# A change to a kernel

A Trainium2 kernel in raw Bass. Each change is traced through the code before it is run; then its result is given, and at the end why.

## The inputs

From the reference program:

~~~python
kernel_name = 'mk_prb_d1_jaxref_r8_b2efb3'
~~~

The reference program's inputs, by name, type and shape:

~~~text
L0_attn_x: float32 [8, 1024, 128]
L0_attn_ln_w: float32 [128]
L0_attn_ln_b: float32 [128]
L0_attn_W_in: float32 [772, 128]
L0_attn_conv_w: float32 [512, 4]
L0_attn_conv_b: float32 [512]
L0_attn_dt_bias: float32 [4]
L0_attn_A_log: float32 [4]
L0_attn_D: float32 [4]
L0_attn_rms_w: float32 [256]
L0_attn_W_out: float32 [128, 256]
L0_ffn_kernel_router_DE: float32 [128, 8]
L0_ffn_kernel_gating_EDF: float32 [8, 128, 256]
L0_ffn_kernel_up_EDF: float32 [8, 128, 256]
L0_ffn_kernel_down_EFD: float32 [8, 256, 128]
~~~

## The kernel

This version passes the check below. Parts that the changes do not touch are left out, as marked.

~~~python
from contextlib import ExitStack
import concourse.bass as bass
from concourse import mybir
F32 = mybir.dt.float32
F32R = mybir.dt.float32r
BF16 = mybir.dt.bfloat16
I32 = mybir.dt.int32
ALU = mybir.AluOpType
ACT = mybir.ActivationFunctionType
AX = mybir.AxisListType.X
P = 128
NB, SEQ, D = 8, 1024, 128
NT = NB * SEQ // P
NH, HD = 4, 64
DI = NH * HD
NS = 128
CONV = DI + 2 * NS
TAPS = 4
PADW = 4
SW = SEQ + PADW
GT = 512
GC = GT // P
NG = NB * SEQ // GT
SC = SEQ // P
NCT = CONV // P
NAT = NCT + DI // P
XT0, BT, CT, ZT0 = 0, 2, 3, 4
ORDER = (BT, CT, XT0, XT0 + 1, ZT0, ZT0 + 1)
HALO = TAPS - 1
E, F = 8, 256
K = 2
ROUTE = E + NH
PS = 2 * P
TP = K * NT + E
MP = TP // 2
ROW = D + 4
R = 4
U = 8
TURN0, TURN1 = 1, MP // U
EPS = 1e-5
EXP_FLOOR = -104.0
MASKED = -1.0e30
def program(nc, x, ln_w, ln_b, w_in_t, w_dt, conv_w, conv_b, dt_bias, a_log, d_skip, rms_w, w_out_t,
            router, gate_w, up_w, down_w, out):
    ctx = ExitStack()
    with ctx:
        def sb(name, shape, dt=F32):
            return ctx.enter_context(nc.sbuf_tensor(name, shape, dt))
        def sem(name):
            return ctx.enter_context(nc.semaphore(name))
        bank = [ctx.enter_context(nc.psum_tensor(f"bank{i}", [P, 512], F32)) for i in range(8)]
        slots_d = nc.dram_tensor("slots_d", (MP * PS, ROW), F32, kind="Internal").ap()
        moe_d = nc.dram_tensor("moe_d", (K * NT * P, D), F32, kind="Internal").ap()
        cs_d = nc.dram_tensor("cs_d", (2, NT * NH * P), F32, kind="Internal").ap()
        ncs_d = nc.dram_tensor("ncs_d", (2 * NH, NT, P), F32, kind="Internal").ap()
        x_sb = sb("x_sb", [P, NT, D])
# ... lines 57 to 63 left out
        wo_sb = sb("wo_sb", [P, 2, D])
        rdt_w = sb("rdt_w", [P, ROUTE])
        ident = sb("ident", [P, P])
        upper = sb("upper", [P, P])
        ones = sb("ones", [P, P])
# ... lines 69 to 76 left out
        lnw_c, lnb_c, cb_c, ds_c, rms_c = (cols[:, 0:1], cols[:, 1:2], cols[:, 2:6], cols[:, 6:8], cols[:, 8:10])
# ... lines 78 to 84 left out
        mean, var, r1, q_in, sq2, r12, nm, t_a, t_b, ssq, nmr1 = (tok[:, i, :] for i in range(11))
# ... lines 86 to 100 left out
        y_sb = sb("y_sb", [P, 2, DI])
        yd_sb = sb("yd_sb", [P, DI])
        yg = sb("yg", [P, 2, DI])
        sq = sb("sq", [P, 2, DI])
# ... lines 105 to 112 left out
        meta_st = sb("meta_st", [P, U, K, 2])
        w_ln = act[:, 0:DI + CONV]
        w_raw, wo_raw = act[:, 2048:2816], act[:, 2816:3072].rearrange("p (j d) -> p j d", j=2)
        proj = raw[:, 0:NCT * (HALO + GT)].rearrange("p (i n) -> p i n", i=NCT)
# ... lines 117 to 168 left out
            "proj_ps", "proj_done", "halo_done", "tap0_done", "taps_done", "silu_done", "gate_silu"))
        (dd_done, l_done, front_done, m_done, xdt_done, xde_done, mid_done, yo_done, y_done, keep_done,
         state_done, yt_done, skip_done, gate_done, sq_done, o_done, o_kept, row_done, xn_done) = (sem(n) for n in (
            "dd_done", "l_done", "front_done", "m_done", "xdt_done", "xde_done", "mid_done", "yo_done",
            "y_done", "keep_done", "state_done", "yt_done", "skip_done", "gate_done", "sq_done", "o_done", "o_kept",
            "row_done", "xn_done"))
        (xt_done, xts_done, gu_done, silu_m, h_done, ht_done, hts_done, id_done, out_done, ym_done) = (
            sem(n) for n in ("xt_done", "xts_done", "gu_done", "silu_m", "h_done", "ht_done", "hts_done", "id_done",
                             "out_done", "ym_done"))
        gu_hi_done, gu_lo_done, xhi_done, meta_done = (sem(n) for n in ("gu_hi_done", "gu_lo_done", "xhi_done", "meta_done"))
        ms_done, rms_sq, rms_done, resid_done, place_free, total_done = (sem(n) for n in (
            "ms_done", "rms_sq", "rms_done", "resid_done", "place_free", "total_done"))
        def by_head(t):
            return t.rearrange("p (h c) -> p h c", h=NH)
        def tile_ix(nn):
            return bass.ds(nn, 1)
        def per_head(t, nn):
            return t[:, tile_ix(nn), :].rearrange("p a h -> p (a h)").unsqueeze(2).broadcast_to([P, NH, HD])
        block = ctx.enter_context(nc.Block())
        def over_sequences(eng, body):
            body(0)
            with eng.Fori(1, NB - 1) as b:
                body(b)
            body(NB - 1)
        def over_pairs(eng, stages, beside=(), begin=None):
            def turn(m, checked):
                for r in range(U):
                    if begin and r % R == 0:
                        begin(m, r // R)
                    for fn, lag in stages:
                        if not checked or 0 <= m * U + r - lag < MP:
                            fn(m + (r - lag) // U, (r - lag) % U)
                    if not isinstance(m, int) or TURN0 - 1 <= m < TURN1:
                        for fn in beside:
                            fn(m - TURN0 + 1, r)
# ... lines 204 to 207 left out
            with eng.Fori(TURN0, TURN1) as m:
                turn(m, False)
            for m in range(TURN1, -(-(MP + max(lags)) // U)):
                turn(m, True)
        def nth(m, r):
            return m * (U // R) + r // R
        def is_first(m):
            return isinstance(m, int) and m <= 0
        def is_last(b):
            return isinstance(b, int) and b == NB - 1
        def group_act(g):
            return act[:, (g % 2) * NAT * GT:(g % 2 + 1) * NAT * GT].rearrange("p (t n) -> p t n", n=GT)
        def in_group(j):
            return slice((j % GC) * P, (j % GC + 1) * P)
        @block.sync
        def _(sp):
            for i in range(8):
                sp.dma_start(x_sb[:, 8 * i:8 * i + 8, :], x[:, 8 * i:8 * i + 8, :]).then_inc(ld_x[i], 16)
            for dst, src in ((cols[:, 0:1], ln_w), (cols[:, 1:2], ln_b), (cols[:, 2:6], conv_b), (cols[:, 6:8], d_skip),
                             (cols[:, 8:10], rms_w), (w_raw, w_in_t), (wdt_sb[:, :], w_dt), (rdt_w[:, 0:E], router),
# ... lines 228 to 246 left out
            def dd_loads(b):
                for i in range(SC // 2):
                    if not (is_first(b) and i < 2):
                        sp.wait_ge(dd_done, b * SC + 2 * i - 2)
                    n = b * SC + 2 * i
                    sp.dma_start(dd_l[0:8, i % 2, :, :].bitcast(F32), ncs_d[:, bass.ds(n, 2), :])\
                        .then_inc(ld_dd[i % 2], 16)
                    sp.dma_start(dd_r[8:10, i % 2, :].bitcast(F32), cs_d[:, bass.ds(n * NH * P, 2 * NH * P)])\
                        .then_inc(ld_dd[i % 2], 16)
            over_sequences(sp, dd_loads)
            def gate_up_load(dst, e, n, signal):
                for g, w in enumerate((gate_w, up_w)):
                    sp.dma_start(dst.rearrange("p (e g f) -> p e g f", e=n, g=2)[:, :, g, :],
                                 w[e:e + n].rearrange("e d f -> d e f")).then_inc(signal, 16)
# ... lines 261 to 269 left out
            def slot_load(m, r):
                if not (is_first(m) and r < R):
                    sp.wait_ge(meta_done, m * U + r - R + 1)
                sp.dma_start(rows[:, r % R, :, :], slots_d[bass.ds((m * U + r) * PS, PS), :]
                             .rearrange("(c p) v -> p c v", c=2)).then_inc(ld_slot[r % R], 16)
            def load_again(m, r):
                sp.wait_ge(place_free, m * U + r + 1)
                sp.dma_start(x_again[r % R], x[:, tile_ix(m * U + r), :].rearrange("p a d -> p (a d)"))\
                    .then_inc(ld_again[r % R], 16)
# ... lines 279 to 287 left out
            for k in range(8):
                sp.wait_ge(total_done, k + 1)
                sp.dma_start(out[:, 8 * k:8 * k + 8, :], x_sb[:, 8 * k:8 * k + 8, :]).then_inc(st_out, 16)
            sp.wait_ge(st_out, 16 * 8)
        @block.gpsimd
        def _(pool):
            n = [0]
            def chain(ins):
                n[0] += 1
                ins.then_inc(pool_chain, 1)
                pool.wait_ge(pool_chain, n[0])
# ... lines 299 to 322 left out
            chain(pool.iota(tokid, pattern=[[1, NT]], base=0, channel_multiplier=NT))
            pool.tensor_copy(ident_b[:, :], ident[:, :]).then_inc(consts, 1)
            pool.wait_ge(ld_w, 16 * 12)
            nc.gpsimd.tensor_tensor(rdt_w[:, E:ROUTE], wdt_sb[:, :], lnw_c.broadcast_to([P, NH]), ALU.mult)\
                .then_inc(wdt_done, 1)
            nc.gpsimd.tensor_tensor(lnb_b[:, :], ones[:, :], lnb_c.broadcast_to([P, P]), ALU.mult).then_inc(lnb_done, 1)
            nc.gpsimd.tensor_tensor(w_ln, w_raw, lnw_c.broadcast_to([P, DI + CONV]), ALU.mult).then_inc(w_ln_done, 1)
            seg = te[8].rearrange("p t e -> p (t e)").rearrange("p (e t) -> p e t", e=E)
            chain(pool.memset(seg, 1.0))
            pool.memset(seg[:, :, 0:1], 0.0).then_inc(seg_done, 1)
            def low_part(it, u):
                g = it * 2 + u
                c = bass.ds(it * SW + PADW + u * GT, GT)
                pool.wait_ge(a_hi, g + 1)
                nc.gpsimd.tensor_tensor(xw_lo[:, c], xt_g[u], xw_hi[:, c].bitcast(F32), ALU.subtract).then_inc(a_lo, 1)
# ... lines 338 to 345 left out
            def inputs_to_end(nn, u):
                pool.wait_ge(xdt_done, nn + 1)
                nc.gpsimd.tensor_tensor(by_head(xde[:, u, :]), by_head(xdt[:, u, :]), per_head(e_end, nn),
                                        ALU.mult).then_inc(xde_done, 1)
            def prepare_ids(b, j):
                nn, r = b * SC + j, j % R
                if not (is_first(b) and j < R):
                    pool.wait_ge(slots_done, 1)
                    pool.wait_ge(scat[r], 16 * K * (b * 2 + j // R))
                nc.gpsimd.tensor_copy(rows[:, r, :, D:D + 2],
                                      meta[:, tile_ix(nn), :, :].rearrange("p a k v -> p (a k) v")).then_inc(row_done, 1)
                nc.gpsimd.tensor_copy(slot_st[:, r, :],
                                      slot_i[:, tile_ix(nn), :].rearrange("p a k -> p (a k)")).then_inc(row_done, 1)
            def prepare_rows(b, j):
                nn, r = b * SC + j, j % R
                pool.wait_ge(xn_done, nn + 1)
                pool.sem_inc(scatters, 1)
                nc.gpsimd.tensor_copy(rows[:, r, 1, 0:D], rows[:, r, 0, 0:D]).then_inc(row_done, 1)
                pool.wait_ge(row_done, 3 * (nn + 1))
                pool.sem_inc(scatters, 1)
            def scatter(r, c):
                nc.gpsimd.indirect_dma_start(
                    out=slots_d, out_offset=bass.IndirectOffsetOnAxis(ap=slot_st[:, r, c:c + 1], axis=0),
                    in_=rows[:, r, c, :], in_offset=None).then_inc(scat[r], 16)
# ... lines 370 to 384 left out
            def moe_scatter(m, r):
                pool.wait_ge(id_done, m * U + r + 1)
                pool.wait_ge(ym_done, m * U + r + 1)
                pool.sem_inc(scatters, 1)
                for c in range(2):
                    nc.gpsimd.indirect_dma_start(
                        out=moe_d, out_offset=bass.IndirectOffsetOnAxis(ap=slot_st[:, r, c:c + 1], axis=0),
                        in_=ym[r % R][:, c * D:(c + 1) * D], in_offset=None,
                        bounds_check=K * NT * P - 1, oob_is_err=False).then_inc(st_moe[r % R], 16)
            over_pairs(pool, [(moe_scatter, 0)])
        @block.scalar
        def _(act_e):
            A = nc.scalar.activation
            n = [0]
            def chain(ins):
                n[0] += 1
                ins.then_inc(act_chain, 1)
                act_e.wait_ge(act_chain, n[0])
# ... lines 403 to 406 left out
            def group(it):
                for u in range(2):
                    g = it * 2 + u
                    act_e.wait_ge(a_tp, g + 1)
                    if not is_first(it):
                        act_e.wait_ge(a_rt, g - 1)
                        act_e.wait_ge(a_lo, g - 1)
                    A(xt_g[u], bank[u][:, :], ACT.Copy).then_inc(a_xt, 1)
                    act_e.wait_ge(sq_q, 1)
                    act_e.wait_ge(a_xt, g + 1)
                    A(xw_hi[:, bass.ds(it * SW + PADW + u * GT, GT)], xt_g[u], ACT.Copy).then_inc(a_hi, 1)
            group(0)
            with act_e.Fori(1, NB) as it:
# ... lines 420 to 422 left out
            act_e.wait_ge(w_ln_done, 1)
            A(w_hi[:, :], w_ln, ACT.Copy).then_inc(w_hi_done, 1)
            for i in range(2):
                A(wo_sb[:, i, :], wo_raw[:, i, :], ACT.Copy, scale=rms_c[:, i:i + 1]).then_inc(w_hi_done, 1)
            act_e.wait_ge(dabs, 1)
            A(th[2], th[1], ACT.Exp, scale=-1.0).then_inc(dexp, 1)
# ... lines 429 to 433 left out
            def keep_proj(g6, i, par):
                act_e.wait_ge(proj_ps, g6 + i + 1)
                t = ORDER[i]
                A(proj[:, t, HALO:] if t < NCT else group_act(par)[:, t, :], bank[0][:, :], ACT.Identity,
                  bias=proj_b[:, t:t + 1]).then_inc(proj_done, 1)
            def tap0(g6, i, par):
                act_e.wait_ge(proj_done, g6 + i + 1)
                t = ORDER[i]
                A(group_act(par)[:, t, :], proj[:, t, HALO:], ACT.Identity, bias=cb_c[:, t:t + 1],
                  scale=taps[:, t, HALO:]).then_inc(tap0_done, 1)
            def halo(g, par, pair):
                t = slice(BT, CT + 1) if pair == 0 else slice(XT0, XT0 + 2)
                src = proj[:, t, GT:] if par else xw_hi[:, 0:HALO].bitcast(F32).unsqueeze(1).broadcast_to([P, 2, HALO])
                A(proj[:, t, 0:HALO], src, ACT.Copy).then_inc(halo_done, 1)
                act_e.wait_ge(halo_done, g * 2 + pair + 1)
            def silu(g, par):
                A(warm[:, 2:3], warm[:, 0:1], ACT.Silu)
                act_e.wait_ge(taps_done, (g + 1) * NCT * HALO)
                act_e.wait_ge(proj_done, (g + 1) * NAT)
                conv, gate = (act[:, (par * NAT + t) * GT:(par * NAT + t + n) * GT]
                              for t, n in ((0, NCT), (NCT, NAT - NCT)))
                tiles = conv.rearrange("p (t n) -> p t n", t=NCT)
                A(tiles[:, :, 0:P], tiles[:, :, 0:P], ACT.Silu).then_inc(silu_done, 1)
                A(tiles[:, :, P:], tiles[:, :, P:], ACT.Silu).then_inc(silu_done, 1)
                A(gate, gate, ACT.Silu).then_inc(gate_silu, 1)
                A(warm[:, 1:2], warm[:, 0:1], ACT.Exp)
            def decays(nn, u):
                act_e.wait_ge(dd_done, nn + 1)
                A(l_sb[:, u, :], bank[2][:, :], ACT.Exp).then_inc(l_done, 1)
# ... lines 463 to 478 left out
            A(tv[7], tv[6], ACT.Exp).then_inc(dp_exp, 1)
            act_e.wait_ge(norm_done, 2)
            act_e.wait_ge(st_zero, 16 * 8)
            act_e.wait_ge(slots_done, 1)
            tap0(NAT, 0, 1)
            def row(nn, r, uses):
                act_e.wait_ge(norm_done, 2)
                if uses is not None:
                    act_e.wait_ge(scat[r], 16 * K * uses)
                t = tile_ix(nn)
                A(rows[:, r, 0, 0:D], x_sb[:, t, :].rearrange("p a d -> p (a d)"), ACT.Identity,
                  bias=nmr1[:, t], scale=r1[:, t]).then_inc(xn_done, 1)
            def keep_out(nn):
                act_e.wait_ge(norm_done, 2)
                act_e.wait_ge(o_done, nn + 1)
                act_e.wait_ge(xn_done, nn + 1)
                A(x_sb[:, tile_ix(nn), :].rearrange("p a d -> p (a d)"), bank[7][:, 0:D], ACT.Copy)
                A(ssq[:, tile_ix(nn)], bank[7][:, D:D + 1], ACT.Copy).then_inc(o_kept, 1)
            def square(nn, u):
                act_e.wait_ge(gate_done, nn + 1)
                A(sq[:, u, :], yg[:, u, :], ACT.Square).then_inc(sq_done, 1)
            def sequence(b):
                first, last = is_first(b), is_last(b)
                for j in range(SC):
                    nn, q, g = b * SC + j, j % GC, j // GC
                    more = not (last and g == 1)
                    nxt, g6 = b * 2 + g + 1, (b * 2 + g + 1) * NAT
                    if q < 3 and not (first and j < 4):
                        keep_out(nn - 4)
                    if q < 3:
                        decays(nn + 1, (j + 1) % 2)
                    for c in {2: (j, j + 1), 3: ()}.get(q, (j,)):
                        row(b * SC + c, c % R, None if first and c < R else b * 2 + c // R)
                    if more and q == 0:
                        halo(nxt, 1 - g, 1)
                        keep_proj(g6, 1, 1 - g)
                        if not (first and j < 1):
                            act_e.wait_ge(mid_done, nn)
                        tap0(g6, 1, 1 - g)
                    if more and q == 1:
                        keep_proj(g6, 3, 1 - g)
                    if more and q == 2:
                        keep_proj(g6, 5, 1 - g)
                    if not (first and j < 2):
                        square(nn - 2, j % 2)
                    if more and q == 0:
                        keep_proj(g6, 2, 1 - g)
                    if more and q == 1:
                        tap0(g6, 2, 1 - g)
                        tap0(g6, 3, 1 - g)
                        keep_proj(g6, 4, 1 - g)
                    if q == 2:
                        if not last:
                            act_e.wait_ge(taps_done, nxt * NCT * HALO + 2 * HALO)
                            halo(nxt + 1, g, 0)
                            keep_proj(g6 + NAT, 0, g)
                            act_e.wait_ge(front_done, nn + 2)
                            tap0(g6 + NAT, 0, g)
                        if more:
                            act_e.wait_ge(m_done, nn + 1)
                            decays(nn + 2, j % 2)
                        if not (first and j < 4):
                            keep_out(nn - 3)
                        if more:
                            silu(nxt, 1 - g)
                    if last and g == 1 and q:
                        weights_high(q - 1)
            def weights_high(i):
                if i < 3:
                    act_e.wait_ge(ld_moe_w, 32)
                else:
                    act_e.wait_ge(ld_moe_w2, 48)
                A(gu_hi[:, i * 1024:(i + 1) * 1024], gu_raw[i], ACT.Copy).then_inc(gu_hi_done, 1)
            over_sequences(act_e, sequence)
            weights_high(3)
            keep_out(NT - 4)
            keep_out(NT - 3)
            for n_ in (NT - 2, NT - 1):
                square(n_, n_ % 2)
            for n_ in (NT - 2, NT - 1):
                keep_out(n_)
            act_e.wait_ge(ms_done, 1)
            A(t_b, t_a, ACT.Sqrt).then_inc(rms_sq, 1)
            def silu_pair(m, r):
                act_e.wait_ge(gu_done, m * U + r + 1)
                for c in range(2):
                    a = A(l_sb[:, r % 2, c * F:(c + 1) * F], bank[2 + 2 * (r % 2) + c][:, 0:F], ACT.Silu)
                a.then_inc(silu_m, 1)
            def hidden_keep(m, r):
                act_e.wait_ge(ht_done, m * U + r + 1)
                A(ht[r % 2], bank[6][:, :], ACT.Copy).then_inc(hts_done, 1)
            def y_keep(m, r):
                if not (is_first(m) and r < R):
                    act_e.wait_ge(st_moe[r % R], 16 * 2 * nth(m, r))
                act_e.wait_ge(out_done, m * U + r + 1)
                A(ym[r % R], bank[1 + 6 * (r % 2)][:, 0:2 * D], ACT.Copy).then_inc(ym_done, 1)
            def residual(m, r):
                act_e.wait_ge(rms_done, 1)
                act_e.wait_ge(ld_again[r % R], 16 * (nth(m, r) + 1))
                t = tile_ix(m * U + r)
                A(x_again[r % R], x_again[r % R], ACT.Identity, bias=nmr1[:, t], scale=r12[:, t])\
                    .then_inc(resid_done, 1)
            over_pairs(act_e, [(y_keep, 6), (silu_pair, 2), (hidden_keep, 4)], [residual])
        @block.tensor
        def _(pe):
            mm = nc.tensor.matmul
            def turn_x(it, u):
                g = it * 2 + u
                if not is_first(it):
                    pe.wait_ge(a_xt, g - 1)
                pe.wait_ge(a_xn, g * 4 + 4)
                for i in range(4):
                    tp = nc.tensor.transpose(bank[u][:, i * P:(i + 1) * P], xn2[u][:, i * P:(i + 1) * P], ident[:, :])
                tp.then_inc(a_tp, 1)
            def route(it, u):
                g = it * 2 + u
                pe.wait_ge(a_xt, g + 1)
                if not is_first(it):
                    pe.wait_ge(a_rs, g - 1)
                for i in range(4):
                    rt = mm(bank[4 + u][:, i * ROUTE:(i + 1) * ROUTE], xt_g[u][:, i * P:(i + 1) * P], rdt_w[:, :],
                            start=True, stop=True)
                rt.then_inc(a_rt, 1)
# ... lines 602 to 604 left out
            pe.wait_ge(lnb_done, 1)
            mm(bank[7][:, 0:NH], lnb_b[:, :], wdt_sb[:, :], start=True, stop=True)
            for t in range(NAT):
                c = slice(DI + t * P, DI + (t + 1) * P) if t < NCT else slice((t - NCT) * P, (t - NCT + 1) * P)
                m = mm(bank[7][:, NH + t:NH + t + 1], w_raw[:, c], lnb_c, start=True, stop=True)
            m.then_inc(dtb_ps, 1)
            pe.wait_ge(wdt_done, 1)
# ... lines 612 to 620 left out
            adt = th[4].rearrange("p t h -> p (t h)")
            mm(bank[7][:, 0:256], upper[:, :], adt, start=True, stop=True)
            mm(bank[7][:, 256:512], ones[:, :], adt, start=True, stop=True).then_inc(cs_ps, 1)
            pe.wait_ge(cs_copied, 2)
            csf = cs_sb[:, :, :].rearrange("p t h -> p (t h)")
            nc.tensor.transpose(bank[6][:, 0:P], csf[:, 0:P], ident[:, :])
            nc.tensor.transpose(bank[6][:, P:2 * P], csf[:, P:2 * P], ident[:, :]).then_inc(csT_ps, 1)
            pe.wait_ge(wdve_done, 5)
            pe.wait_ge(w_hi_done, 3)
# ... lines 630 to 632 left out
            def project(b, half, g6, i):
                if not (isinstance(g6, int) and g6 + i < 1):
                    pe.wait_ge(proj_done, g6 + i)
                t = ORDER[i]
                c = slice(DI + t * P, DI + (t + 1) * P) if t < NCT else slice((t - NCT) * P, (t - NCT + 1) * P)
                for a, (w, v) in enumerate(((w_hi, xw_hi), (w_hi, xw_lo), (w_lo, xw_hi))):
                    m = mm(bank[0][:, :], w[:, c], v[:, bass.ds(b * SW + PADW + half * GT, GT)], start=(a == 0),
                           stop=(a == 2))
                m.then_inc(proj_ps, 1)
            def exponents(b, j):
                nn, pr, o = b * SC + j, (j // 2) % 2, j % 2
                pe.wait_ge(ld_dd[pr], 32 * (b * 2 + j // 4 + 1))
                if not (is_first(b) and j < 1):
                    pe.wait_ge(l_done, nn)
                mm(bank[2][:, :], dd_l[:, pr, o, :], dd_r[:, pr, o * NH * P:(o + 1) * NH * P], start=True, stop=False)
                mm(bank[2][:, :], ident_b[:, :], mask_b[:, :].unsqueeze(1).broadcast_to([P, NH, P]),
                   start=False, stop=True).then_inc(dd_done, 1)
            def front(b, j):
                if j % GC < 2:
                    pe.wait_ge(silu_done, (b * 2 + j // GC) * 2 + j % GC + 1)
                ab, cs, fb = group_act(j // GC), in_group(j), bank[3 + j % 2]
                mm(fb[:, 0:P], ab[:, BT, cs], ab[:, CT, cs], start=True, stop=True)
                for i, t in enumerate((XT0, XT0 + 1, BT)):
                    tp = nc.tensor.transpose(fb[:, (i + 1) * P:(i + 2) * P], ab[:, t, cs], ident[:, :])
                tp.then_inc(front_done, 1)
            def middle(b, j):
                nn, u = b * SC + j, j % 2
                if is_first(b) and j < 1:
                    pe.wait_ge(m_done, 1)
                else:
                    pe.wait_ge(y_done, nn)
                    if j % GC == 0:
                        pe.wait_ge(m_done, nn + 1)
                pe.wait_ge(xde_done, nn + 1)
                for h in range(NH):
                    mm(bank[5][:, h * HD:(h + 1) * HD], m_sb[:, u, h * P:(h + 1) * P],
                       xdt[:, u, h * HD:(h + 1) * HD], start=True, stop=True)
                if j:
                    mm(bank[5][:, DI:2 * DI], group_act(j // GC)[:, CT, in_group(j)], state[:, :], start=True, stop=True)
                mm(bank[6][:, 0:DI], b_sb[:, u, :], xde[:, u, :], start=True, stop=True).then_inc(mid_done, 1)
            def turn_y(nn, u, early):
                pe.wait_ge(y_done, nn + 1)
                if not early:
                    pe.wait_ge(skip_done, nn)
                for c in range(2):
                    tp = nc.tensor.transpose(bank[1][:, c * P:(c + 1) * P], y_sb[:, u, c * P:(c + 1) * P], ident[:, :])
                tp.then_inc(yt_done, 1)
            def project_out(nn, u, early):
                pe.wait_ge(sq_done, nn + 1)
                if not early:
                    pe.wait_ge(o_kept, nn)
                for c in range(2):
                    mm(bank[7][:, 0:D], yg[:, u, c * P:(c + 1) * P], wo_sb[:, c, :], start=(c == 0), stop=(c == 1))
                for c in range(2):
                    m = mm(bank[7][:, D:D + 1], sq[:, u, c * P:(c + 1) * P], ones[:, 0:1], start=(c == 0),
                           stop=(c == 1))
                m.then_inc(o_done, 1)
            pe.wait_ge(e_done, 2)
            pe.wait_ge(csp_done, 4)
            for i in range(NAT):
                project(0, 0, 0, i)
            pe.wait_ge(oh_done, 1)
            ohf = oh_b.rearrange("p t e -> p e t")
            mm(bank[4][:, :], strict_b[:, :], ohf, start=True, stop=True)
            mm(bank[5][:, :], ones_b[:, :], ohf, start=True, stop=True).then_inc(rank_ps, 1)
            exponents(0, 0)
            front(0, 0)
            project(0, 1, NAT, 0)
            pe.wait_ge(slots_done, 1)
            def sequence(b):
                first, last = is_first(b), is_last(b)
                for j in range(SC):
                    nn, q, g = b * SC + j, j % GC, j // GC
                    ahead = not (last and j == SC - 1)
                    more = not (last and g == 1) and q < 3
                    nxt = (b if g == 0 else b + 1), 1 - g, (b * 2 + g + 1) * NAT
                    if q < 3:
                        exponents(b, j + 1)
                    if more and q == 0:
                        project(*nxt, 1)
                    if q < 3:
                        front(b, j + 1)
                    if more and q:
                        project(*nxt, 2 * q + 1)
                    if not (first and j < 3):
                        project_out(nn - 3, (j - 3) % 2, first and j < 4)
                    if q == 2 and not (last and g == 1):
                        exponents(b, j + 2)
                    if q == 2 and not last:
                        project(b + 1, g, (b * 2 + g + 2) * NAT, 0)
                    middle(b, j)
                    if not (first and j < 1):
                        turn_y(nn - 1, (j - 1) % 2, first and j < 2)
                    if ahead and q == 3:
                        front(b, j + 1)
                    if more and q < 2:
                        project(*nxt, 2 * q + 2)
            over_sequences(pe, sequence)
            project_out(NT - 3, (NT - 3) % 2, False)
            turn_y(NT - 1, (NT - 1) % 2, False)
            project_out(NT - 2, (NT - 2) % 2, False)
            project_out(NT - 1, (NT - 1) % 2, False)
            pe.wait_ge(o_kept, NT)
            pe.wait_ge(gu_lo_done, 1)
            pe.wait_ge(eid_done, 1)
            experts = {}
            def read_experts(m, half):
                for i in range(3 if half == 0 else 1):
                    n = m * 2 + half - i
                    if not isinstance(m, int) or 0 <= n < MP // R:
                        _, experts[half - i] = nc.values_load_multi_w_load_instructions(
                            eid[0:1, bass.ds(n * (2 * R), 2 * R)], engines=[nc.tensor.engine], min_val=0,
                            max_val=E - 1, skip_runtime_bounds_check_because="counts of bases passed, at most E - 1")
            def experts_of(r, lag):
                now = (r + lag) % U
                i = now - lag
                return experts[i // R][2 * (i % R):2 * (i % R) + 2]
            def gate_up(m, r):
                ex = experts_of(r, 2)
                pe.wait_ge(xts_done, m * U + r + 1)
                if not (is_first(m) and r < 2):
                    pe.wait_ge(h_done, m * U + r - 1)
                for c in range(2):
                    for a, (xs, w) in enumerate(((x_hi, gu_hi), (x_hi, gu_lo), (x_lo, gu_hi))):
                        gu = mm(bank[2 + 2 * (r % 2) + c][:, :], xs[:, r % 2, c * P:(c + 1) * P],
                                w[:, bass.ds(ex[c] * (2 * F), 2 * F)], start=(a == 0), stop=(a == 2))
                gu.then_inc(gu_done, 1)
            def turn_x(m, r):
                pe.wait_ge(ld_slot[r % R], 16 * (nth(m, r) + 1))
                if not (is_first(m) and r < 1):
                    pe.wait_ge(xts_done, m * U + r)
                for c in range(2):
                    tp = nc.tensor.transpose(bank[0][:, c * P:(c + 1) * P], rows[:, r % R, c, 0:D], ident[:, :])
                tp.then_inc(xt_done, 1)
            def turn_h(m, r):
                pe.wait_ge(h_done, m * U + r + 1)
                if not (is_first(m) and r < 1):
                    pe.wait_ge(hts_done, m * U + r)
                for i in range(4):
                    tp = nc.tensor.transpose(bank[6][:, i * P:(i + 1) * P], hid[r % 4][:, i * P:(i + 1) * P],
                                             ident[:, :])
                tp.then_inc(ht_done, 1)
            def down(m, r):
                ex = experts_of(r, 5)
                pe.wait_ge(hts_done, m * U + r + 1)
                if not (is_first(m) and r < 2):
                    pe.wait_ge(ym_done, m * U + r - 1)
                for c in range(2):
                    for f in range(2):
                        o = mm(bank[1 + 6 * (r % 2)][:, c * D:(c + 1) * D], ht[r % 2][:, (2 * c + f) * P:(2 * c + f + 1) * P],
                               dn_sb[:, bass.ds(ex[c] * (2 * D) + f * D, D)], start=(f == 0), stop=(f == 1))
                o.then_inc(out_done, 1)
            over_pairs(pe, [(gate_up, 2), (turn_x, 0), (turn_h, 4), (down, 5)], begin=read_experts)
        @block.vector
        def _(dve):
            V = nc.vector
            n = [0]
            def chain(ins):
                n[0] += 1
                ins.then_inc(dve_chain, 1)
                dve.wait_ge(dve_chain, n[0])
# ... lines 794 to 821 left out
            def norm_group(it, u):
                g = it * 2 + u
                if not is_first(it):
                    dve.wait_ge(a_tp, g - 1)
                for i in range(4):
                    t = bass.ds(it * 8 + u * 4 + i, 1)
                    V.tensor_scalar(xn2[u][:, i * P:(i + 1) * P], x_sb[:, t, :].rearrange("p a d -> p (a d)"),
                                    nm[:, t], r12[:, t], ALU.add, ALU.mult).then_inc(a_xn, 1)
            norm_group(0, 0)
            norm_group(0, 1)
            def routes_kept(it, u):
                g = it * 2 + u
                dve.wait_ge(a_rt, g + 1)
                V.tensor_copy(route_sb[:, bass.ds(g * 4, 4), :],
                              bank[4 + u][:, 0:4 * ROUTE].rearrange("p (t c) -> p t c", c=ROUTE)).then_inc(a_rs, 1)
# ... lines 837 to 846 left out
            def over_tok(c):
                return c.unsqueeze(1).broadcast_to([P, NT, NH])
# ... lines 849 to 888 left out
            hi, lo, nhi, nlo = (csp[:, i, :, :] for i in range(4))
            V.tensor_copy(hi, tp).then_inc(csp_done, 1)
            dve.wait_ge(csp_done, 1)
            V.tensor_tensor(lo, tp, hi.bitcast(F32), ALU.subtract).then_inc(csp_done, 1)
            dve.wait_ge(csp_done, 2)
            V.tensor_scalar(nhi, hi.bitcast(F32), -1.0, None, ALU.mult).then_inc(csp_done, 1)
            V.tensor_scalar(nlo, lo.bitcast(F32), -1.0, None, ALU.mult).then_inc(csp_done, 1)
            def other_taps(g, par, lo, hi):
                for n_ in range(lo, hi):
                    i, k = divmod(n_, HALO)
                    t = ORDER[i]
                    if k:
                        dve.wait_ge(taps_done, g * NCT * HALO + n_)
                    else:
                        dve.wait_ge(tap0_done, g * NCT + i + 1)
                    V.scalar_tensor_tensor(out=group_act(par)[:, t, :], in0=proj[:, t, k:k + GT],
                                           scalar=taps[:, t, k:k + 1], in1=group_act(par)[:, t, :],
                                           op0=ALU.mult, op1=ALU.add).then_inc(taps_done, 1)
            def over_e(c):
                return c.unsqueeze(2).broadcast_to([P, NT, E])
            def over_t(c):
                return c.unsqueeze(1).broadcast_to([P, NT, E])
# ... lines 911 to 945 left out
            chain(V.memset(base[:, 0:1], 0.0))
            chain(V.tensor_tensor_scan(base[:, 1:E], ones[:, 0:E - 1], ntl[:, 0:E - 1], 0.0, ALU.mult, ALU.add))
            chain(V.tensor_scalar(base_s, base, float(P), None, ALU.mult))
            by_expert = place.rearrange("p (e t) -> p e t", e=E)
# ... lines 950 to 960 left out
            dve.wait_ge(e_done, 3)
            def by_token(b, j, fill):
                nn, u = b * SC + j, j % 2
                fb = bank[3 + u]
                dve.wait_ge(front_done, nn + 1)
                steps = dt6[:, tile_ix(nn), :].rearrange("p a h -> p (a h)").unsqueeze(2).broadcast_to([P, NH + 2, HD])
                V.tensor_tensor(xb[:, u, :].rearrange("p (h c) -> p h c", c=HD),
                                fb[:, P:4 * P].rearrange("p (h c) -> p h c", c=HD), steps, ALU.mult).then_inc(xdt_done, 1)
                fill()
                dve.wait_ge(l_done, nn + 1)
                V.tensor_tensor(m_sb[:, u, :].rearrange("p (h l) -> p h l", h=NH),
                                l_sb[:, u, :].rearrange("p (h l) -> p h l", h=NH),
                                fb[:, 0:P].unsqueeze(1).broadcast_to([P, NH, P]), ALU.mult).then_inc(m_done, 1)
            def outputs(b, j):
                nn, u, later = b * SC + j, j % 2, b * (SC - 1) + j
                dve.wait_ge(mid_done, nn + 1)
                if j:
                    if not (is_first(b) and j == 1):
                        dve.wait_ge(y_done, nn)
                    V.tensor_tensor(by_head(yo_sb[:, :]), by_head(bank[5][:, DI:2 * DI]), per_head(e_cs, nn),
                                    ALU.mult).then_inc(yo_done, 1)
                    dve.wait_ge(keep_done, later)
                    V.tensor_tensor(state[:, :], state_k[:, :], bank[6][:, 0:DI], ALU.add).then_inc(state_done, 1)
                    dve.wait_ge(yo_done, later)
                    V.tensor_tensor(y_sb[:, u, :], yo_sb[:, :], bank[5][:, 0:DI], ALU.add).then_inc(y_done, 1)
                else:
                    V.tensor_copy(state[:, :], bank[6][:, 0:DI]).then_inc(state_done, 1)
                    V.tensor_copy(y_sb[:, u, :], bank[5][:, 0:DI]).then_inc(y_done, 1)
            def pair_experts():
                chain(V.memset(eid_f[0:1, :], 0.0))
                for e in range(1, E):
                    chain(V.scalar_tensor_tensor(out=eid_f[0:1, :], in0=iota_f[0:1, :], scalar=base[0:1, e:e + 1],
                                                 in1=eid_f[0:1, :], op0=ALU.is_ge, op1=ALU.add))
                V.tensor_copy(eid[:, :], eid_f[0:1, :]).then_inc(eid_done, 1)
            def skip(nn, j):
                ab, cs = group_act(j // GC), in_group(j)
                dve.wait_ge(yt_done, nn + 1)
                if not (isinstance(nn, int) and nn < 1):
                    dve.wait_ge(gate_done, nn)
                for c in range(2):
                    sk = V.scalar_tensor_tensor(out=yd_sb[:, c * P:(c + 1) * P], in0=ab[:, XT0 + c, cs],
                                                scalar=ds_c[:, c:c + 1], in1=bank[1][:, c * P:(c + 1) * P],
                                                op0=ALU.mult, op1=ALU.add)
                sk.then_inc(skip_done, 1)
            def gate(nn, j, group):
                ab, cs, u = group_act(j // GC), in_group(j), j % 2
                dve.wait_ge(skip_done, nn + 1)
                if j % GC == 0:
                    dve.wait_ge(gate_silu, group + 1)
                V.tensor_tensor(yg[:, u, :].rearrange("p (c l) -> p c l", c=2),
                                yd_sb[:, :].rearrange("p (c l) -> p c l", c=2), ab[:, ZT0:ZT0 + 2, cs],
                                ALU.mult).then_inc(gate_done, 1)
            FILL = (((0, 0), (0, 0), (0, 0), (3, 5)),
                    ((5, 6), (0, 0), (6, 7), (7, 8)),
                    ((8, 10), (10, 11), (11, 12), (0, 0)),
                    ((0, 0), (0, 1), (1, 2), (2, 3)))
            by_token(0, 0, lambda: None)
            other_taps(1, 1, 0, HALO)
            def sequence(b):
                first, last = is_first(b), is_last(b)
                for j in range(SC):
                    nn, q, g = b * SC + j, j % GC, j // GC
                    def fill(place):
                        if q == 3 and not last:
                            other_taps(b * 2 + g + 2, g, *FILL[q][place])
                        if q < 3 and not (last and g == 1):
                            other_taps(b * 2 + g + 1, 1 - g, *FILL[q][place])
                    if q:
                        outputs(b, j - 1)
                    if not (first and j < 2):
                        skip(nn - 2, (j - 2) % SC)
                    fill(0)
                    if not (first and j < 2):
                        gate(nn - 2, (j - 2) % SC, b * 2 + (j - 2) // GC)
                    fill(1)
                    if q == 3:
                        outputs(b, j)
                    if not (last and j == SC - 1):
                        by_token(b, j + 1, lambda: fill(2))
                    fill(3)
                    if first and j == 3:
                        pair_experts()
                    if last and g == 1 and q:
                        weights_low(q - 1)
            def weights_low(i):
                dve.wait_ge(gu_hi_done, i + 1)
                c = slice(i * 1024, (i + 1) * 1024)
                w = V.tensor_tensor(gu_lo[:, c], gu_raw[i], gu_hi[:, c].bitcast(F32), ALU.subtract)
                if i == 3:
                    w.then_inc(gu_lo_done, 1)
            over_sequences(dve, sequence)
            for n_ in (NT - 2, NT - 1):
                skip(n_, n_ % SC)
                gate(n_, n_ % SC, NG - 1)
            weights_low(3)
            dve.wait_ge(o_kept, NT)
            V.tensor_scalar(t_a, ssq, 1.0 / DI, EPS, ALU.mult, ALU.add).then_inc(ms_done, 1)
            dve.wait_ge(rms_sq, 1)
            chain(V.reciprocal(var, t_b))
# ... lines 1060 to 1062 left out
            def x_keep(m, r):
                dve.wait_ge(xt_done, m * U + r + 1)
                V.tensor_copy(x_hi[:, r % 2, :], bank[0][:, 0:PS]).then_inc(xhi_done, 1)
                dve.wait_ge(xhi_done, m * U + r + 1)
                V.tensor_tensor(x_lo[:, r % 2, :], bank[0][:, 0:PS], x_hi[:, r % 2, :].bitcast(F32), ALU.subtract)\
                    .then_inc(xts_done, 1)
                V.tensor_copy(meta_st[:, r, :, :], rows[:, r % R, :, D:D + 2]).then_inc(meta_done, 1)
            def hidden(m, r):
                dve.wait_ge(silu_m, m * U + r + 1)
                dve.wait_ge(meta_done, m * U + r + 1)
                for c in range(2):
                    h = V.scalar_tensor_tensor(out=hid[r % 4][:, c * F:(c + 1) * F],
                                               in0=l_sb[:, r % 2, c * F:(c + 1) * F],
                                               scalar=meta_st[:, r, c, 1:2],
                                               in1=bank[2 + 2 * (r % 2) + c][:, F:2 * F], op0=ALU.mult, op1=ALU.mult)
                h.then_inc(h_done, 1)
            def destination(m, r):
                if not is_first(m):
                    dve.wait_ge(st_moe[r % R], 16 * 2 * (nth(m, r) - 1))
                V.tensor_copy(slot_st[:, r, :], meta_st[:, r, :, 0]).then_inc(id_done, 1)
            def residual(m, r):
                dve.wait_ge(resid_done, m * U + r + 1)
                t = tile_ix(m * U + r)
                xt = x_sb[:, t, :].rearrange("p a d -> p (a d)")
                V.scalar_tensor_tensor(out=xt, in0=xt, scalar=var[:, t], in1=x_again[r % R], op0=ALU.mult,
                                       op1=ALU.add).then_inc(place_free, 1)
            over_pairs(dve, [(x_keep, 0), (hidden, 2), (destination, 3)], [residual])
            dve.wait_ge(place_free, NT + R)
            for k in range(8):
                xk = x_sb[:, 8 * k:8 * k + 8, :]
                dve.wait_ge(ld_sum[k][0], 16)
                chain(V.tensor_tensor(xk, xk, y_ch[k][0], ALU.add))
                dve.wait_ge(ld_sum[k][1], 16)
                V.tensor_tensor(xk, xk, y_ch[k][1], ALU.add).then_inc(total_done, 1)
def kernel(**inputs):
# ... lines 1098 to 1123 left out
    for name, v in arrays.items():
        v = np.ascontiguousarray(v)
        feeds[f"in_{name}"] = v
        args.append(nc.dram_tensor(f"in_{name}", v.shape, mybir.dt.from_np(v.dtype), kind="ExternalInput").ap())
    args.append(nc.dram_tensor("out_0", (P, NT, D), F32, kind="ExternalOutput").ap())
# ... lines 1129 to 1133 left out
~~~

## The check

Each version is built for the chip and then run in the instruction-level simulator with its race detector on. The run must end, and the outputs must be finite and agree with the reference within bounds. A version can fail by a data race, a semaphore race, a deadlock, NaN or inf, wrong values, a read of memory that it has not written, or a refusal by the build. The simulator fills memory that was never written with NaN and refuses most reads of bytes that still belong to an earlier tile.

## Change 1, to the kernel above

~~~diff
--- before.py
+++ after.py
@@ -178,6 +178,7 @@
         gu_hi_done, gu_lo_done, xhi_done, meta_done = (sem(n) for n in ("gu_hi_done", "gu_lo_done", "xhi_done", "meta_done"))
         ms_done, rms_sq, rms_done, resid_done, place_free, total_done = (sem(n) for n in (
             "ms_done", "rms_sq", "rms_done", "resid_done", "place_free", "total_done"))
+        out_ps = [bank[7][:, u * 2 * P:u * 2 * P + D + 1] for u in range(2)]
         def by_head(t):
             return t.rearrange("p (h c) -> p h c", h=NH)
         def tile_ix(nn):
@@ -488,12 +489,12 @@
                 t = tile_ix(nn)
                 A(rows[:, r, 0, 0:D], x_sb[:, t, :].rearrange("p a d -> p (a d)"), ACT.Identity,
                   bias=nmr1[:, t], scale=r1[:, t]).then_inc(xn_done, 1)
-            def keep_out(nn):
+            def keep_out(nn, u):
                 act_e.wait_ge(norm_done, 2)
                 act_e.wait_ge(o_done, nn + 1)
                 act_e.wait_ge(xn_done, nn + 1)
-                A(x_sb[:, tile_ix(nn), :].rearrange("p a d -> p (a d)"), bank[7][:, 0:D], ACT.Copy)
-                A(ssq[:, tile_ix(nn)], bank[7][:, D:D + 1], ACT.Copy).then_inc(o_kept, 1)
+                A(x_sb[:, tile_ix(nn), :].rearrange("p a d -> p (a d)"), out_ps[u][:, 0:D], ACT.Copy)
+                A(ssq[:, tile_ix(nn)], out_ps[u][:, D:D + 1], ACT.Copy).then_inc(o_kept, 1)
             def square(nn, u):
                 act_e.wait_ge(gate_done, nn + 1)
                 A(sq[:, u, :], yg[:, u, :], ACT.Square).then_inc(sq_done, 1)
@@ -504,7 +505,7 @@
                     more = not (last and g == 1)
                     nxt, g6 = b * 2 + g + 1, (b * 2 + g + 1) * NAT
                     if q < 3 and not (first and j < 4):
-                        keep_out(nn - 4)
+                        keep_out(nn - 4, j % 2)
                     if q < 3:
                         decays(nn + 1, (j + 1) % 2)
                     for c in {2: (j, j + 1), 3: ()}.get(q, (j,)):
@@ -521,6 +522,8 @@
                         keep_proj(g6, 5, 1 - g)
                     if not (first and j < 2):
                         square(nn - 2, j % 2)
+                    if q == 3 and not (first and j < 4):
+                        keep_out(nn - 4, j % 2)
                     if more and q == 0:
                         keep_proj(g6, 2, 1 - g)
                     if more and q == 1:
@@ -537,8 +540,6 @@
                         if more:
                             act_e.wait_ge(m_done, nn + 1)
                             decays(nn + 2, j % 2)
-                        if not (first and j < 4):
-                            keep_out(nn - 3)
                         if more:
                             silu(nxt, 1 - g)
                     if last and g == 1 and q:
@@ -551,12 +552,12 @@
                 A(gu_hi[:, i * 1024:(i + 1) * 1024], gu_raw[i], ACT.Copy).then_inc(gu_hi_done, 1)
             over_sequences(act_e, sequence)
             weights_high(3)
-            keep_out(NT - 4)
-            keep_out(NT - 3)
+            keep_out(NT - 4, 0)
+            keep_out(NT - 3, 1)
             for n_ in (NT - 2, NT - 1):
                 square(n_, n_ % 2)
             for n_ in (NT - 2, NT - 1):
-                keep_out(n_)
+                keep_out(n_, n_ % 2)
             act_e.wait_ge(ms_done, 1)
             A(t_b, t_a, ACT.Sqrt).then_inc(rms_sq, 1)
             def silu_pair(m, r):
@@ -680,11 +681,11 @@
             def project_out(nn, u, early):
                 pe.wait_ge(sq_done, nn + 1)
                 if not early:
-                    pe.wait_ge(o_kept, nn)
+                    pe.wait_ge(o_kept, nn - 1)
                 for c in range(2):
-                    mm(bank[7][:, 0:D], yg[:, u, c * P:(c + 1) * P], wo_sb[:, c, :], start=(c == 0), stop=(c == 1))
+                    mm(out_ps[u][:, 0:D], yg[:, u, c * P:(c + 1) * P], wo_sb[:, c, :], start=(c == 0), stop=(c == 1))
                 for c in range(2):
-                    m = mm(bank[7][:, D:D + 1], sq[:, u, c * P:(c + 1) * P], ones[:, 0:1], start=(c == 0),
+                    m = mm(out_ps[u][:, D:D + 1], sq[:, u, c * P:(c + 1) * P], ones[:, 0:1], start=(c == 0),
                            stop=(c == 1))
                 m.then_inc(o_done, 1)
             pe.wait_ge(e_done, 2)
@@ -715,7 +716,7 @@
                     if more and q:
                         project(*nxt, 2 * q + 1)
                     if not (first and j < 3):
-                        project_out(nn - 3, (j - 3) % 2, first and j < 4)
+                        project_out(nn - 3, (j - 3) % 2, first and j < 5)
                     if q == 2 and not (last and g == 1):
                         exponents(b, j + 2)
                     if q == 2 and not last:
~~~

### Trace

1. Hunks in order.
- Names: `out_ps` becomes two views of `bank[7]`, columns `u * 256` to `u * 256 + 129`.
- `keep_out(nn, u)`: ScalarE reads `out_ps[u]` in place of `bank[7][:, 0:D+1]`. The waits on `norm_done`, `o_done` and `xn_done` are unchanged.
- `sequence` on ScalarE: `keep_out(nn - 4, j % 2)` for q < 3. A new call of the same form comes after `square` at q == 3. The extra `keep_out(nn - 3)` at q == 2 goes.
- Tail: `keep_out` gains parities 0, 1 and `n_ % 2`.
- `project_out`: TensorE writes `out_ps[u]`, and its wait falls from `o_kept >= nn` to `o_kept >= nn - 1`.
- `sequence` on TensorE: `early` widens from `j < 4` to `j < 5`.

2. Are the views legal and disjoint? View 0 covers columns 0 to 128 and view 1 covers 256 to 384, out of 512 fp32 columns. Each is [128, 129] fp32 and lies inside one 2 KiB bank. TensorE writes PSUM in fp32 and ScalarE reads it, both of which are legal. Disjoint columns do not make disjoint banks, though: both views are bank 7, across all four quadrants.

3. Is every token tile kept once and in order? In the first sequence, j = 4, 5, 6, 7 keep tiles 0, 1, 2, 3, the last by the q == 3 line. For b = 1, j = 0 to 7 (nn = 8 to 15) keep 4 to 11. In the last sequence, nn = 63 keeps 59, and the tail keeps 60, 61, 62, 63. That is 64 increments of `o_kept`, which meets `pe.wait_ge(o_kept, NT)`.

4. Do the parities agree? `project_out(nn - 3, (j - 3) % 2, ...)` uses the parity of its tile, since SC = 8 is even. `keep_out(nn - 4, j % 2)` also uses the parity of its tile. In the tail, 60 gives 0 and 61 gives 1. The reader and writer name the same half.

5. Can the moved call deadlock? At q == 3, ScalarE step nn needs `o_done >= nn - 3`, from `project_out(nn - 4)` at TensorE step nn - 1. At TensorE step nn, `project_out(nn - 3)` needs `sq_done >= nn - 2` and `o_kept >= nn - 4`. These come from `square(nn - 3)` and `keep_out(nn - 5)`, both at ScalarE step nn - 1. For nn = 7, ScalarE needs TensorE step 6, and TensorE step 7 needs ScalarE step 6. Each dependency points to an earlier step, so there is no cycle here.

6. Is a half overwritten before it is read? `project_out(2)` at j = 5 waits `o_kept >= 1`, so `keep_out(0)` has finished with view 0. `project_out(3)` waits for 2, and a middle tile 20 waits for 19, meaning tile 18 is kept. Tiles 0 and 1 are exempt by `first and j < 5`, and tile 1's wait would be zero anyway. The bytes of one half are protected.

7. Does `start=(c == 0)` harm the other half? The Trainium skill's PSUM page states that a first matmul clears the written bits of the whole bank on the quadrants it writes, but not the data. Each pair of matmuls in `project_out` is issued consecutively on TensorE, so no group in the other view is open at that time. The kept numbers survive, so this does not give wrong sums.

8. Are TensorE and ScalarE now in bank 7 together? Take tiles 0 and 1. `project_out(0)` at TensorE j = 3 raises `o_done` to 1. At ScalarE j = 4, `keep_out(0, 0)` passes `o_done >= 1` and reads columns 0 to 128. TensorE at j = 4 reaches `project_out(1, 1, True)`. Its only wait is `sq_done >= 2`, met by `square(1)` at ScalarE j = 3, before `keep_out(0)`. Nothing in these two functions orders the read of view 0 against the write of view 1.

9. Could an earlier TensorE wait in that step supply the order? `exponents(0, 5)` waits `l_done >= 5`, which is `decays(4)`. That is issued by the q == 2 line at ScalarE j = 2. `project(*nxt, 1)` with g6 = 12 waits `proj_done >= 13`, from `keep_proj(12, 0, ...)`, also at j = 2. `front(0, 5)` waits for `silu_done`, issued by `silu` at j = 2. All three precede `keep_out(0)`, so none makes it finish first.

10. Could the opposite order hold, with `keep_out(0)` after `project_out(1)`? That needs `o_done >= 2`, while `keep_out` asks for only 1. `xn_done` comes from ScalarE itself and `norm_done` belongs to the setup. The preceding `square(1)` depends on `gate_done`, `skip_done` and `yt_done` for tile 1. `turn_y(1)` is at TensorE j = 2, before `project_out(1)`. Neither direction is ordered.

11. Does the pattern recur? For tile N, `project_out(N)` waits for `o_kept >= N - 1`, proving only `keep_out(N - 2)`. `keep_out(N - 1)` waits for `o_done >= N`, proving only `project_out(N - 1)`. For N = 20 the counts are 19 and 20, leaving `keep_out(19)` and `project_out(20)` unordered. At N = 4, ScalarE j = 7, the new call follows `square(5)`, whose chain reaches `turn_y(5)` at TensorE j = 6. `project_out(4)` is at j = 7, so that placement does not help. In the tail, `project_out(63)` waits for 62, and `keep_out(62)` may still be reading.

12. Does the earlier code have this overlap? Its `pe.wait_ge(o_kept, nn)` held `project_out(nn)` until `keep_out(nn - 1)` had completed. The changed count drops precisely that protection. The skill's PSUM page says a TensorE write and a ScalarE read in one bank and quadrant collide even at disjoint columns, raise an error and mostly spoil the read.

13. Are the other buffers still ordered? `gate(nn)` reuses `yg[u]` after `skip(nn)`, which waits for `turn_y(nn)`. On TensorE that follows `project_out(nn - 2)`, and matmuls complete in program order. `sq[u]` follows through `gate_done`. `x_sb` is overwritten only after `xn_done`. These close.

14. The left-out parts of `kernel`, `over_pairs` and `sequence` are not needed for this pair; the verdict rests on the printed lines. Deadlock, parity and value questions closed. What stands is an unordered ScalarE read and TensorE write in bank 7, first met by tiles 0 and 1 and repeated for later pairs. The forecast is a data race by PSUM bank conflict. The remaining doubt is that disjoint columns might escape the detector.

Verdict before the run: it fails with a data race (chance of passing: 8 in 100).

### Result

The version failed with a data race.

~~~text
PsumBankConflict: PSUM bank conflict (core 0): PE WRITE(bank7) and the earlier Activation READ(bank7) both use PSUM bank 7, partitions 0-31, and nothing orders them: the earlier instruction is Activation instruction #95 and engine PE is only synchronized with Activation instructions through #93.
Prior Instruction I-1527 : ACT Activation out=[dt.float32@tok_set+576:[[704, 128], [1, 1]]] in=[dt.float32@bank7_set+128:[[512, 128], [1, 1]], 0, 1, 0] func=ActivationFunctionType.Copy  update:S[o_kept]++1
Current Instruction I-2866 :  PE Matmult wait:S[sq_done]>=2 out=[dt.float32@bank7_set+256:[[512, 128], [1, 128]]] in=[dt.float32@wo_sb_set:[[256, 128], [1, 128]], dt.float32@yg_set+256:[[512, 128], [1, 128]]] start_tensor_calc=True stop_tensor_calc=False tile_size=(128, 128) tile_position=(0, 0) 
~~~

## Why change 1 failed

Another version passed the same check. Against the failing version (the hunks that bear on the fault; 3 others are left out):

~~~diff
--- before.py
+++ after.py
@@ -178,7 +178,8 @@
         gu_hi_done, gu_lo_done, xhi_done, meta_done = (sem(n) for n in ("gu_hi_done", "gu_lo_done", "xhi_done", "meta_done"))
         ms_done, rms_sq, rms_done, resid_done, place_free, total_done = (sem(n) for n in (
             "ms_done", "rms_sq", "rms_done", "resid_done", "place_free", "total_done"))
-        out_ps = [bank[7][:, u * 2 * P:u * 2 * P + D + 1] for u in range(2)]
+        out_ps = (bank[7], bank[1])
+        yt_ps = bank[6][:, DI:2 * DI]
         def by_head(t):
             return t.rearrange("p (h c) -> p h c", h=NH)
         def tile_ix(nn):
@@ -662,6 +663,8 @@
                     pe.wait_ge(m_done, 1)
                 else:
                     pe.wait_ge(y_done, nn)
+                    if not (is_first(b) and j < 2):
+                        pe.wait_ge(skip_done, nn - 1)
                     if j % GC == 0:
                         pe.wait_ge(m_done, nn + 1)
                 pe.wait_ge(xde_done, nn + 1)
@@ -671,12 +674,12 @@
                 if j:
                     mm(bank[5][:, DI:2 * DI], group_act(j // GC)[:, CT, in_group(j)], state[:, :], start=True, stop=True)
                 mm(bank[6][:, 0:DI], b_sb[:, u, :], xde[:, u, :], start=True, stop=True).then_inc(mid_done, 1)
-            def turn_y(nn, u, early):
+            def turn_y(nn, u):
                 pe.wait_ge(y_done, nn + 1)
-                if not early:
+                if not isinstance(nn, int) or nn > 0:
                     pe.wait_ge(skip_done, nn)
                 for c in range(2):
-                    tp = nc.tensor.transpose(bank[1][:, c * P:(c + 1) * P], y_sb[:, u, c * P:(c + 1) * P], ident[:, :])
+                    tp = nc.tensor.transpose(yt_ps[:, c * P:(c + 1) * P], y_sb[:, u, c * P:(c + 1) * P], ident[:, :])
                 tp.then_inc(yt_done, 1)
             def project_out(nn, u, early):
                 pe.wait_ge(sq_done, nn + 1)
@@ -975,6 +978,8 @@
             def outputs(b, j):
                 nn, u, later = b * SC + j, j % 2, b * (SC - 1) + j
                 dve.wait_ge(mid_done, nn + 1)
+                if not (is_first(b) and j < 1):
+                    dve.wait_ge(yt_done, nn)
                 if j:
                     if not (is_first(b) and j == 1):
                         dve.wait_ge(y_done, nn)
@@ -1000,12 +1005,14 @@
                     dve.wait_ge(gate_done, nn)
                 for c in range(2):
                     sk = V.scalar_tensor_tensor(out=yd_sb[:, c * P:(c + 1) * P], in0=ab[:, XT0 + c, cs],
-                                                scalar=ds_c[:, c:c + 1], in1=bank[1][:, c * P:(c + 1) * P],
+                                                scalar=ds_c[:, c:c + 1], in1=yt_ps[:, c * P:(c + 1) * P],
                                                 op0=ALU.mult, op1=ALU.add)
                 sk.then_inc(skip_done, 1)
             def gate(nn, j, group):
                 ab, cs, u = group_act(j // GC), in_group(j), j % 2
                 dve.wait_ge(skip_done, nn + 1)
+                if not isinstance(nn, int) or nn > 1:
+                    dve.wait_ge(o_done, nn - 1)
                 if j % GC == 0:
                     dve.wait_ge(gate_silu, group + 1)
                 V.tensor_tensor(yg[:, u, :].rearrange("p (c l) -> p c l", c=2),
~~~

The reported pair is `keep_out(0, 0)`'s second copy, ScalarE #95, which reads `bank7` column 128 into `ssq` (`tok_set+576`), and `project_out(1, 1, True)`'s first matmul, which writes `bank7` from column 256.

`out_ps` puts both views in bank 7. With `early` widened to `j < 5`, tile 1's only wait is `sq_done` >= 2. `square(1)` meets it at ScalarE j = 3, and the two copies of `keep_out(0, 0)` follow at j = 4; hence the order known through #93 and not #95. Later tiles wait for `o_kept` >= nn - 1, which proves only tile nn - 2 kept. The original count nn held TensorE back until tile nn - 1 was kept.

The repair's `out_ps = (bank[7], bank[1])` gives neighbouring tiles different banks, so nn - 1 suffices: a cure. Bank 1 is freed by moving the transposes and `skip`'s read to `yt_ps` in bank 6, where the added `skip_done` and `yt_done` waits separate TensorE from VectorE.

The deciding rule comes from the Trainium skill's PSUM page: two engines in one bank and quadrant collide even at disjoint columns, with an error and mostly wrong reads. The message applies the same rule, so a chip would be exposed whenever the accesses overlap in time; not run there.

The trace in hindsight. Steps 8 to 10 decided it: they name `keep_out(0)` and `project_out(1)`, the message's pair, and show that neither direction is ordered. Recounted, the waits in step 9 hold: `l_done` 5 comes from `decays(4)`, `proj_done` 13 from `keep_proj(12, 0, ...)`, and `silu_done` 4 from `silu`, all at ScalarE j = 2. Step 11's counts 19 and 20 also hold. The result settles step 14's doubt: disjoint columns do not escape the detector. The race for later tiles and the tail follows from the code but is not run. The trace named no second fault. Step 9's counts include the first `decays`, `silu` and `keep_proj` calls, which lie in left-out lines; the printed waits before and inside `sequence` require them.

To carry over. When a PSUM result is double-buffered by columns and its wait relaxed by one tile, check that the two halves lie in different banks, because disjoint columns of one bank and quadrant still need TensorE's write ordered with ScalarE's read.
